# Tanh-gated causal cross-attention followed by a tanh-gated SiLU feed-forward block

A Trainium2 kernel in raw Bass, and a series of changes to it. Each change is traced through the code, then its result is given.

The first half walks 16 units of batch and head group in 32 periods, each covering two heads and 13 key tiles. In a period PE writes scores into PSUM banks, ScalarE turns them into a ring of eight `probs` slots with `Exp`, and PE multiplies those with V into `ps_o`; VectorE meanwhile takes row maxima for later periods, adds finished attention into `x_sb`, and computes layer-norm statistics. SP loads keys, stacked operands and weight slices, and Pool builds masks and copies V. The second half runs the feed-forward network per batch with weights split into high and low parts. Hand-counted semaphores order the engines, and `exp_done`, `pv_done`, `max_read` and `ot_ready` start with credits for buffers that are free at the outset.

## The inputs

The reference program's inputs, by name, type and shape:

~~~text
x: float32 [4, 512, 512]
ctx_2048: float32 [4, 1601, 512]
g_xattn: float32 [1]
g_ffn: float32 [1]
L0_ffn_w_gate: float32 [512, 2048]
L0_ffn_w_up: float32 [512, 2048]
L0_ffn_w_down: float32 [2048, 512]
~~~

## The kernel

This version passes the check below. Parts that the changes do not touch are left out, as marked.

~~~python
from contextlib import ExitStack
import concourse.bass as bass
from concourse import mybir
F32 = mybir.dt.float32
F32R = mybir.dt.float32r
BF16 = mybir.dt.bfloat16
F16 = mybir.dt.float16
U32 = mybir.dt.uint32
ALU = mybir.AluOpType
ACT = mybir.ActivationFunctionType
AX = mybir.AxisListType
P = 128
HEADS = 16
HD = 32
EPS = 1e-5
MASKED = -1e30
S_BANKS = 2
M_BANKS = 3
P_RING = 8
def gated_cross_attention_ffn(nc, x, ctx_kv, g_xattn, g_ffn, w_gate, w_up, w_down, out):
    B, SQ, D = x.shape
    SK = ctx_kv.shape[1]
    INNER = w_gate.shape[1]
    QT = SQ // P
    HG = P // HD
    G = D // P
    UNITS = B * G
    KT = -(-SK // P)
    KLAST = SK - (KT - 1) * P
    SHIFT = SK - SQ
    SKP = SK + SK % 2
    SCALE = float(HD) ** -0.5
    VW = HD + 1
    def q_start(kt):
        return max(0, (P * kt - SHIFT) // 2 * 2)
    def key_rows(kt):
        return KLAST if kt == KT - 1 else P
    MASKW = P + 2
# ... lines 39 to 52 left out
    CHUNKS = [(t, a, w) for t in range(QT) for a, w in max_chunks(t)]
    NCH = len(CHUNKS)
    PER_T = [len(max_chunks(t)) for t in range(QT)]
    EXPS = 2 * KT
    GROUPS = -(-KT // 4)
    TG = GROUPS + 1
    STACK_DMAS = 2 * 3 * 2
    SCAN = G * INNER // 8
# ... lines 61 to 63 left out
    with ExitStack() as outer:
        def sem(name):
            return outer.enter_context(nc.semaphore(name))
        def keep(name, shape, dt=F32):
            return outer.enter_context(nc.sbuf_tensor(name, shape, dt))
# ... lines 69 to 77 left out
        mean = keep("mean", [P, B, QT])
        rstd = keep("rstd", [P, B, QT])
        w_raw = keep("w_raw", [P, 3, SCAN])
        inv_scale = keep("inv_scale", [P, 3])
        w_scale = keep("w_scale", [P, 3])
        w_loaded = [sem(f"w_loaded{i}") for i in range(3)]
        ln_chain = sem("ln_chain")
        rstd_ready = sem("rstd_ready")
        gates_loaded = sem("gates_loaded")
        tanh_ready = sem("tanh_ready")
        x_loaded = [sem("x_loaded_first"), sem("x_loaded_rest")]
        sp_passed = sem("sp_passed")
        pool_passed = sem("pool_passed")
        dve_passed = sem("dve_passed")
        NORM_LINKS = 14
        def norm_stats(dve, turn, b):
            done = [NORM_LINKS * turn]
            v, y, t = (w[:, :] for w in (var, root, tmp_s))
            def link(ins):
                ins.then_inc(ln_chain, 1)
                done[0] += 1
                dve.wait_ge(ln_chain, done[0])
            for n in range(QT):
                xs = x_sb[:, :, n, :].rearrange("p (b g) d -> p b g d", b=B)[:, b]
                last = dve.bn_stats(stats[:, n, :], xs)
            link(last)
            dve.sem_inc(dve_passed, 1)
            for n in range(QT):
                last = dve.bn_aggr(mv[:, n, :], stats[:, n, :])
            link(last)
            dve.tensor_copy(mean[:, b, :], mv[:, :, 0])
            link(dve.tensor_scalar(v, mv[:, :, 1], EPS, None, ALU.add))
            link(dve.reciprocal(t, v))
            link(dve.tensor_scalar(t.bitcast(U32), t.bitcast(U32), 1, None, ALU.logical_shift_right))
            link(dve.tensor_scalar(y, t, 0.97 * 2.0 ** 63.5, None, ALU.mult))
            for step in range(3):
                link(dve.tensor_tensor(t, y, y, ALU.mult))
                link(dve.scalar_tensor_tensor(t, t, -0.5, v, ALU.mult, ALU.mult))
                if step < 2:
                    link(dve.scalar_tensor_tensor(y, t, 1.5, y, ALU.add, ALU.mult))
            dve.scalar_tensor_tensor(rstd[:, b, :], t, 1.5, y, ALU.add, ALU.mult).then_inc(rstd_ready, 1)
        JB = INNER // SQ
        M = 4
        PIECES = 6 * JB
        ORDER = [(0, 0), (0, 1), *((j - k // 2, k) for j in range(1, JB) for k in range(3)), (JB - 1, 2)]
        w_rest = sem("w_rest")
        def load_piece(sp, q):
            j, kind, half = *ORDER[q // 2], q % 2
            if q >= 3:
                sp.wait_ge(w_rest, q - 2)
            dst = w_raw[:, q % 3, :].rearrange("p (a n) -> p a n", a=2)
            if kind < 2:
                w = (w_gate, w_up)[kind].rearrange("(c p) n -> p c n", p=P)
                src = w[:, 2 * half:2 * half + 2, SQ * j:SQ * j + SQ]
            else:
                src = w_down[SQ * j:SQ * j + SQ, :].rearrange("(p m) d -> p m d", m=M)[:, 2 * half:2 * half + 2, :]
            sp.dma_start(dst, src).then_inc(w_loaded[q % 3], 16)
        with ExitStack() as ctx:
            def sb(name, shape, dt=F32):
                return ctx.enter_context(nc.sbuf_tensor(name, shape, dt))
            def pb(name, shape, dt=F32):
                return ctx.enter_context(nc.psum_tensor(name, shape, dt))
# ... lines 140 to 197 left out
            LOOPS = UNITS // 2 - 1
            def all_periods(eng, period):
                period(0, 0, True, 2)
                with eng.Fori(0, LOOPS) as it:
                    for c in range(1, 4):
                        period(it, c, True, 2)
                    period(it + 1, 0, True, 2)
                for c in range(1, 4):
                    period(LOOPS, c, False, 3 - c)
            CUTS = [0, 2, 4, 5, 8, 11, 14, 17, 19, 21, 23, 24, 25, 26]
            def chunks_at(p, c, kt, left):
                if isinstance(p, int) and p == 0:
                    return [(1 + i // (2 * NCH), 1 + i // (2 * NCH), i % (2 * NCH)) for i in range(4 * kt, 4 * kt + 4)]
                return [(p + 2, (c + 2) % 4, i) for i in range(CUTS[kt], CUTS[kt + 1])] if left == 2 else []
            def score_bank(kt, hh, left):
                return ps_s[hh] if left == 2 or (kt + left) % 2 == 1 else ps_max[hh]
            START_BANKS = [ps_t, ps_m, ps_s[0], ps_s[1], ps_t]
            START_CHUNKS = {14: 0, 17: 1, 20: 2, 22: 3, 24: 4}
            def turn_bank(v, i):
                return START_BANKS[i] if isinstance(v, int) and v < 2 else ps_t
            def max_reads_before(p, i):
                n = 2 * NCH
                last = i - M_BANKS if i >= M_BANKS else (n - 1 - (n - 1 - i) % M_BANKS) - n
                return n * p + last + 1 + M_BANKS
            TURN_STEPS = {0: {8: 0, 10: 1, 12: 2}, 1: {1: 3, 3: 4}}
            def join_step(p):
                return 7 if isinstance(p, int) and p == 0 else 0
            def row_steps(p):
                return (9, 10) if isinstance(p, int) and p == 0 else (4, 5)
            @block.sync
            def _(sp):
# ... lines 229 to 231 left out
                def load_kv(b, g, par):
                    src = ctx_v[b, g]
                    sp.dma_start(kv_sb[:, par, 0:KT - 1, :],
                                 src[0:(KT - 1) * P, :].rearrange("(t p) d -> p t d", p=P)
                                 ).then_inc(kv_loaded[par], 16)
                    sp.dma_start(kv_sb[0:KLAST, par, KT - 1, :], src[(KT - 1) * P:SK, :]
                                 ).then_inc(kv_loaded[par], 16)
                def load_x(b):
                    for g in range(G):
                        sp.dma_start(x_sb[:, b * G + g, :, :], x_v[:, b, g]).then_inc(x_loaded[min(b, 1)], 16)
                def scan_weights(n):
                    if not (isinstance(n, int) and n == 0):
                        sp.wait_ge(scan_read, 3 * n)
                        sp.sem_inc(sp_passed, 1)
                    for i, w in enumerate((w_gate, w_up, w_down)):
                        src = w.rearrange("a n -> (a n)").rearrange("(p n k) -> n p k", p=P, k=SCAN)
                        sp.dma_start(w_raw[:, i, :], src[n]).then_inc(scan_loaded, 16)
                def fill_stacks(v, par, r):
                    if not (isinstance(v, int) and v < 2):
                        sp.wait_ge(s_ready, EXPS * (2 * (v - 2) + r + 1))
                    for done, stack, parts in ((TG - 1, k_stack, (kT_hi, kT_hi, kT_lo)),
                                               (TG, q_stack, (qT_hi, qT_lo, qT_hi))):
                        sp.wait_ge(lo_ready, TG * v + done)
                        for j in (2 * r, 2 * r + 1):
                            for n, part in enumerate(parts):
                                sp.dma_start(stack[HD * n:HD * n + HD, 4 * par + j, :].bitcast(F32),
                                             part[HD * j:HD * j + HD, :].bitcast(F32)
                                             ).then_inc(stack_loaded[2 * par + r], 16)
                def free_kv(v):
                    sp.wait_ge(t_ready, TG * v + GROUPS)
                    sp.sem_inc(sp_passed, 1)
                    sp.wait_ge(v_ready, 2 * (v + 1))
                    sp.sem_inc(sp_passed, 1)
                load_kv(0, 0, 0)
# ... lines 266 to 273 left out
                fill_stacks(1, 1, 0)
                def period(it, c, more, left):
                    par, r = c // 2, c % 2
                    u = 2 * it + par
                    if r == 0 and (more or c == 0):
                        fill_stacks(u + 1, 1 - par, 1)
                    if c == 1:
                        scan_weights(it)
                    if r == 1 and more:
                        free_kv(u + 1)
                        if c == 1:
                            load_kv((it + 1) // 2, 2 * ((it + 1) % 2) + 1, 1)
                        else:
                            load_kv(((it + 2) // 2) % B, 2 * ((it + 2) % 2), 0)
                        fill_stacks(u + 2, par, 0)
                all_periods(sp, period)
                sp.wait_ge(scan_read, 24)
                for q in range(3):
                    load_piece(sp, q)
                sp.wait_ge(kv_loaded[0], 32 * (UNITS // 2 + 1))
            @block.gpsimd
            def _(pool):
                pool.memset(ident[:, :], 0.0)
                pool.memset(ident_b[:, :], 0.0)
                pool.memset(kT_hi[:, SK:SKP].bitcast(F32), 0.0)
                pool.memset(kT_lo[:, SK:SKP].bitcast(F32), 0.0)
                pool.memset(mask_k[:, :], 0.0)
                pool.memset(mask_q[:, :], 0.0).then_inc(consts_zero, 1)
                pool.wait_ge(consts_zero, 1)
                for m in (ident, ident_b):
                    pool.affine_select(out=m[:, :], in_=m[:, :], compare_op=ALU.not_equal, fill=1.0,
                                       base=0, pattern=[[-1, P]], channel_multiplier=1)
                pool.affine_select(out=mask_k[:, :], in_=mask_k[:, :], compare_op=ALU.is_gt, fill=MASKED,
                                   base=0, pattern=[[1, MASKW]], channel_multiplier=-1)
                pool.affine_select(out=mask_q[:, :], in_=mask_q[:, :], compare_op=ALU.is_gt, fill=MASKED,
                                   base=0, pattern=[[-1, P]], channel_multiplier=1).then_inc(consts_ready, 1)
                pool.memset(v_ones[:, :, :, :, :], 1.0)
                pool.memset(oT[:, :, :], 0.0).then_inc(consts_zero, 1)
                def copy_v(v, loads, par):
                    pool.wait_ge(kv_loaded[par], 32 * loads)
                    if not (isinstance(v, int) and v < 2):
                        pool.wait_ge(pv_done, 2 * EXPS * (v - 1) + P_RING)
                    pool.sem_inc(pool_passed, 1)
                    pool.tensor_copy(v_ones[:, par, 0:KT - 1, :, 0:HD],
                                     kv_sb[:, par, 0:KT - 1, :].rearrange("p t (h d) -> p t h d", h=HG)
                                     ).then_inc(v_ready, 1)
                    pool.tensor_copy(v_ones[0:KLAST, par, KT - 1, :, 0:HD],
                                     kv_sb[0:KLAST, par, KT - 1, :].rearrange("p (h d) -> p h d", h=HG)
                                     ).then_inc(v_ready, 1)
                pool.wait_ge(consts_zero, 2)
                copy_v(0, 1, 0)
                def period(it, c, more, left):
                    par = c // 2
                    if c == 0 or (c == 2 and more):
                        copy_v(2 * it + par + 1, it + 1 + par, 1 - par)
                all_periods(pool, period)
                pool.wait_ge(amax_ready, 1)
                pool.partition_all_reduce(amax_all[:, :], amax[:, :], P, bass.bass_isa.ReduceOp.max
                                          ).then_inc(amax_shared, 1)
            @block.scalar
            def _(act):
                act.sem_inc(exp_done, S_BANKS)
                act.sem_inc(o_copied, 1)
                act.wait_ge(gates_loaded, 32)
# ... lines 338 to 345 left out
                def copy_row(p, c, hh):
                    act.wait_ge(row_ready, 2 * p + hh + 1)
                    act.activation(q_stack[3 * HD:3 * HD + 1, 2 * c + hh, :], ps_m[3 * HD:3 * HD + 1, :],
                                   ACT.Copy).then_inc(row_copied, 1)
# ... lines 350 to 359 left out
                for hh in range(2):
                    copy_row(0, 0, hh)
                def period(it, c, more, left):
                    p = 4 * it + c
                    u = 2 * it + c // 2
                    for kt in range(KT):
                        K, w = key_rows(kt), SQ - q_start(kt)
                        for hh in range(2):
                            e = 2 * kt + hh
                            act.wait_ge(s_ready, EXPS * p + e + 1)
                            act.wait_ge(pv_done, EXPS * p + e + 1)
                            act.activation(probs[0:K, (EXPS * c + e) % P_RING, 0:w], score_bank(kt, hh, left)[0:K, 0:w],
                                           ACT.Exp, scale=SCALE).then_inc(exp_done, 1)
                        if kt == 0:
                            if not (isinstance(p, int) and p == 0):
                                copy_o(p - 1, (c + 3) % 4)
                        if more and kt in TURN_STEPS[c % 2]:
                            if TURN_STEPS[c % 2][kt] == 0:
                                for r in range(2):
                                    act.wait_ge(stack_loaded[2 * (1 - c // 2) + r],
                                                16 * STACK_DMAS * (it + 1 + c // 2))
                            round_hi(u + 2, TURN_STEPS[c % 2][kt])
                        if left and kt in row_steps(p):
                            copy_row(p + 1, (c + 1) % 4, row_steps(p).index(kt))
                all_periods(act, period)
                copy_o(4 * LOOPS + 3, 3)
            @block.vector
            def _(dve):
                dve.sem_inc(max_read, M_BANKS)
                dve.memset(ps_o[:, :], 0.0)
                dve.memset(k_stack[3 * HD:3 * HD + 1, :, :].bitcast(F32), 1.0).then_inc(ones_row, 1)
                def unit_norms(turn, b):
                    dve.wait_ge(rstd_ready, turn + 1)
                    for dst, src in ((mean_u, mean), (rstd_u, rstd)):
                        dve.tensor_copy(
                            dst[:, :, :].rearrange("p (b g) t -> p b g t", b=B)[:, b],
                            src[:, b, :].unsqueeze(1).to_broadcast([P, G, QT])
                            ).then_inc(unit_stats, 1)
                def norm_q(v, par, tiles):
                    for t in tiles:
                        last = dve.tensor_scalar(xq[:, par, t, :], x_sb[:, v, t, :], mean_u[:, v, t:t + 1],
                                                 rstd_u[:, v, t:t + 1], ALU.subtract, ALU.mult)
                    if QT - 1 in tiles:
                        last.then_inc(xq_ready, 1)
                def rest_lo(v, i):
                    dve.wait_ge(hi_ready, TG * v + i + 1)
                    if i < GROUPS:
                        s = slice(512 * i, min(SK, 512 * i + 512))
                        dve.tensor_tensor(kT_lo[:, s], turn_bank(v, i)[:, 0:s.stop - s.start], kT_hi[:, s].bitcast(F32),
                                          ALU.subtract).then_inc(lo_ready, 1)
                    else:
                        dve.tensor_tensor(qT_lo[:, :], turn_bank(v, i)[:, :], qT_hi[:, :].bitcast(F32),
                                          ALU.subtract).then_inc(lo_ready, 1)
# ... lines 413 to 417 left out
                def join_max(p, c):
                    dve.wait_ge(max_read, 2 * NCH * (p + 1) + M_BANKS)
                    n, t = PER_T[0], PER_T.index(PER_T[-1])
                    dve.tensor_reduce(neg_max[:, c % 2, :, 0:t],
                                      max_part[:, c % 2, :, 0:n * t].rearrange("p h (t n) -> p h t n", n=n),
                                      AX.X, ALU.max, negate=True).then_inc(neg_ready, 1)
                    dve.tensor_reduce(neg_max[:, c % 2, :, t:QT],
                                      max_part[:, c % 2, :, n * t:NCH].rearrange("p h (t n) -> p h t n", t=QT - t),
                                      AX.X, ALU.max, negate=True).then_inc(neg_ready, 1)
                def add_attention(p, c, u):
                    o = ps_m[:, :].rearrange("p (t w) -> p t w", t=QT)
                    dve.wait_ge(ot_ready, p + 3)
                    dve.reciprocal(den_inv[:, :, :], o[:, :, HD:HD + 65:64]).then_inc(tail_chain, 1)
                    dve.wait_ge(tail_chain, 2 * p + 1)
                    for hh in range(2):
                        last = dve.scalar_tensor_tensor(
                            att[:, :, hh, :], o[:, :, 64 * hh:64 * hh + HD], tanhs[:, 0:1],
                            den_inv[:, :, hh:hh + 1].to_broadcast([P, QT, HD]), ALU.mult, ALU.mult)
                    last.then_inc(tail_chain, 1)
                    dve.wait_ge(tail_chain, 2 * p + 2)
                    xs = x_sb[:, u, :, 64 * (c % 2):64 * (c % 2) + 64]
                    dve.tensor_tensor(xs, xs, att[:, :, :, :].rearrange("p t h d -> p t (h d)"),
                                      ALU.add).then_inc(x_added, 1)
                for i in range(GROUPS):
                    rest_lo(0, i)
                dve.wait_ge(x_loaded[0], 16 * G)
                norm_stats(dve, 0, 0)
                unit_norms(0, 0)
                dve.wait_ge(unit_stats, 2)
                norm_q(0, 0, range(QT))
                rest_lo(0, GROUPS)
                for i in range(2 * NCH):
                    read_max(0, 0, i)
                    if i < QT:
                        norm_q(1, 1, (i,))
                    if i in START_CHUNKS:
                        rest_lo(1, START_CHUNKS[i])
                join_max(0, 0)
                dve.wait_ge(tanh_ready, 1)
                NORM_STEPS = [4, 6, 7, 9]
                def read_scan(n, i):
                    dve.wait_ge(scan_loaded, 48 * (n + 1))
                    dve.tensor_reduce(amax_part[:, i, n, :], w_raw[:, i, :], AX.X, ALU.max,
                                      apply_absolute_value=True).then_inc(scan_read, 1)
                def join_scans():
                    dve.wait_ge(scan_read, 24)
                    dve.tensor_reduce(amax[:, :], amax_part[:, :, :, 0], AX.X, ALU.max).then_inc(amax_ready, 1)
                def weight_scales():
                    dve.wait_ge(amax_shared, 1)
                    dve.tensor_scalar(amax[:, :], amax_all[:, :], 1e-30, None, ALU.max).then_inc(scale_chain, 1)
                    dve.wait_ge(scale_chain, 1)
                    dve.tensor_scalar(pow2[:, :].bitcast(U32), amax[:, :].bitcast(U32), 0x7F800000, None,
                                      ALU.bitwise_and).then_inc(scale_chain, 1)
                    dve.wait_ge(scale_chain, 2)
                    dve.tensor_scalar(inv_scale[:, :], pow2[:, :], 2.0 ** -14, None, ALU.mult
                                      ).then_inc(scale_chain, 1)
                    dve.wait_ge(scale_chain, 3)
                    dve.reciprocal(w_scale[:, :], inv_scale[:, :]).then_inc(scale_chain, 1)
                def period(it, c, more, left):
                    p = 4 * it + c
                    u = 2 * it + c // 2
                    if c == 2 and not more:
                        join_scans()
                    if c == 3 and not more:
                        weight_scales()
                        norm_stats(dve, LOOPS + 1, B - 2)
                    for kt in range(KT):
                        if left and kt == join_step(p):
                            join_max(p + 1, (c + 1) % 4)
                        for chunk in chunks_at(p, c, kt, left):
                            read_max(*chunk)
                        if kt == 2:
                            prev = 2 * it - 1 if c == 0 else 2 * it + (c - 1) // 2
                            if not (isinstance(p, int) and p == 0):
                                add_attention(p - 1, (c + 3) % 4, prev)
                        if more and kt in TURN_STEPS[c % 2]:
                            rest_lo(u + 2, TURN_STEPS[c % 2][kt])
                        if c % 2 == 0 and more and kt in NORM_STEPS:
                            if kt == NORM_STEPS[0]:
                                dve.wait_ge(unit_stats, 2 * ((it + 1) // 2 + 1) if not isinstance(it, int) else 2)
                            norm_q((u + 2) % UNITS, c // 2, (NORM_STEPS.index(kt),))
                        if c == 1 and kt in (6, 8, 10):
                            read_scan(it, (6, 8, 10).index(kt))
                        if c == 3 and more and kt == 8:
                            dve.wait_ge(x_loaded[1], 16 * G * (B - 1))
                            norm_stats(dve, it + 1, (it + 1) % B)
                            unit_norms(it + 1, (it + 1) % B)
                all_periods(dve, period)
                add_attention(4 * LOOPS + 3, 3, 2 * LOOPS + 1)
            @block.tensor
            def _(pe):
                pe.sem_inc(pv_done, P_RING)
                pe.sem_inc(ot_ready, 2)
                pe.wait_ge(consts_ready, 1)
                pe.wait_ge(ones_row, 1)
                def turn(v, loads, par, i):
                    bank = turn_bank(v, i)
                    if not (isinstance(v, int) and v < 2):
                        pe.wait_ge(lo_ready, TG * v + i)
                    elif i == TG - 1 or v == 1:
                        pe.wait_ge(lo_ready, TG * v + 1 if i == TG - 1 else TG)
                    if i < GROUPS:
                        pe.wait_ge(kv_loaded[par], 32 * loads)
                        for t in range(4 * i, min(KT, 4 * i + 4)):
                            K = key_rows(t)
                            last = pe.transpose(bank[:, P * (t % 4):P * (t % 4) + K], kv_sb[0:K, par, t, :],
                                                ident[0:K, 0:K])
                    else:
                        pe.wait_ge(xq_ready, v + 1)
                        for t in range(QT):
                            last = pe.transpose(bank[:, P * t:P * t + P], xq[:, par, t, :], ident[:, :])
                    last.then_inc(t_ready, 1)
                def score_max(p, c, i):
                    hh, n = i // NCH, i % NCH
                    t, a, w = CHUNKS[n]
                    bank = ps_max[i % M_BANKS]
                    pe.wait_ge(max_read, max_reads_before(p, i))
                    masked = n + 1 == NCH or CHUNKS[n + 1][0] != t
                    last = pe.matmul(bank[:, 0:w], q_stack[0:3 * HD, 2 * c + hh, P * t:P * t + P],
                                     k_stack[0:3 * HD, 2 * c + hh, a:a + w], start=True, stop=True)
                    if masked:
                        last = pe.matmul(bank[:, w - P:w], ident_b[:, :], mask_q[:, :], start=False, stop=True,
                                         skip_group_check=True)
                    last.then_inc(max_scored, 1)
                def max_row(p, c, hh):
                    pe.wait_ge(neg_ready, 2 * (p + 1))
                    for t in range(QT):
                        last = pe.matmul(ps_m[3 * HD:3 * HD + 1, P * t:P * t + P], neg_max[:, c % 2, hh, t:t + 1],
                                         ident_b[:, :], start=True, stop=True)
                    last.then_inc(row_ready, 1)
                def score(p, c, kt, hh, left):
                    K, q0, slot = key_rows(kt), q_start(kt), 2 * c + hh
                    bank = score_bank(kt, hh, left)
                    e = 2 * kt + hh
                    if left == 2 or (left == 1 and e < 4):
                        pe.wait_ge(exp_done, EXPS * p + e + 1)
                        if left == 1 and e == 2:
                            pe.wait_ge(max_read, 8 * NCH * (LOOPS + 1) + M_BANKS)
                    else:
                        pe.wait_ge(exp_done, EXPS * p + e - 1)
# ... lines 558 to 564 left out
                    last.then_inc(s_ready, 1)
                def values(p, c, kt, hh, unit=None):
                    K, q0, e = key_rows(kt), q_start(kt), 2 * kt + hh
                    pe.wait_ge(exp_done, EXPS * p + e + 1 + S_BANKS)
# ... lines 569 to 579 left out
                                            ident[0:64 + VW, 0:64 + VW])
                    last.then_inc(ot_ready, 1)
                for i in range(TG):
                    turn(0, 1, 0, i)
                pe.wait_ge(stack_loaded[0], 16 * STACK_DMAS)
                for i in range(2 * NCH):
                    score_max(0, 0, i)
                    if i in START_CHUNKS:
                        turn(1, 1, 1, START_CHUNKS[i])
                pe.wait_ge(lo_ready, 2 * TG)
                max_row(0, 0, 0)
                pe.wait_ge(row_copied, 1)
                max_row(0, 0, 1)
                def period(it, c, more, left):
                    p = 4 * it + c
                    u = 2 * it + c // 2
                    first = isinstance(p, int) and p == 0
                    if left == 2:
                        if first:
                            pe.wait_ge(stack_loaded[1], 16 * STACK_DMAS)
                        else:
                            pe.wait_ge(stack_loaded[(c + 2) % 4], 16 * STACK_DMAS * (it + 1 + c // 2))
                    for kt in range(KT):
                        chunks = chunks_at(p, c, kt, left)
                        half = len(chunks) // 2
                        if kt == 0:
                            pe.wait_ge(row_copied, 2 * (p + 1))
                        score(p, c, kt, 0, left)
                        for chunk in chunks[:half]:
                            if first and chunk[0] == 2 and chunk[2] == 0:
                                pe.wait_ge(stack_loaded[2], 16 * STACK_DMAS)
                            score_max(*chunk)
                        score(p, c, kt, 1, left)
                        if more and kt in TURN_STEPS[c % 2]:
                            turn(u + 2, it + 2, c // 2, TURN_STEPS[c % 2][kt])
                        if kt == 2 and not first:
                            turn_o(p - 1, (c + 3) % 4)
                        if left and kt == row_steps(p)[0]:
                            if not first:
                                pe.wait_ge(x_added, p)
                            max_row(p + 1, (c + 1) % 4, 0)
                        if left and kt == row_steps(p)[1]:
                            pe.wait_ge(row_copied, 2 * (p + 1) + 1)
                            max_row(p + 1, (c + 1) % 4, 1)
                        for hh in range(2):
                            if kt > 0:
                                values(p, c, kt - 1, hh, u)
                            elif not first:
                                values(p - 1, (c + 3) % 4, KT - 1, hh)
                        for chunk in chunks[half:]:
                            if first and chunk[0] == 2 and chunk[2] == 0:
                                pe.wait_ge(stack_loaded[2], 16 * STACK_DMAS)
                            score_max(*chunk)
                all_periods(pe, period)
                p = 4 * LOOPS + 3
                for hh in range(2):
                    values(p, 3, KT - 1, hh)
                pe.wait_ge(x_added, p)
                turn_o(p, 3)
        with ExitStack() as ctx:
            def sb(name, shape, dt=F32):
                return ctx.enter_context(nc.sbuf_tensor(name, shape, dt))
            def pb(name, shape, dt=F32):
                return ctx.enter_context(nc.psum_tensor(name, shape, dt))
            IT = JB * M
            X_SCALE = 256.0
            HID_SCALE = 2.0 ** -50
# ... lines 647 to 693 left out
            def raw(q):
                return w_raw[:, q % 3, :].rearrange("p (a n) -> p a n", a=2)
            def pieces_after(i):
                j, m = i // M, i % M
                q = 4 + 6 * j + 2 * (m - 1)
                return range(q, q + 2) if m < 3 and 4 <= q < PIECES else ()
# ... lines 700 to 704 left out
            def is_batch(b, n):
                return isinstance(b, int) and b == n
            XT_BANKS = [ps_g[0], ps_u[0], ps_g[1], ps_u[1]]
            @block.sync
            def _(sp):
                for q in range(3, PIECES):
                    load_piece(sp, q)
                def store(b):
                    for t in range(QT):
                        sp.wait_ge(y_ready, QT * b + t + 1)
                        sp.sem_inc(sp_passed, 1)
                        xv = x_sb[:, :, t, :].rearrange("p (b g) d -> p b g d", b=B)
                        sp.dma_start(out_v[b, t].rearrange("p (g d) -> p g d", g=G), xv[:, b]).then_inc(y_stored, 16)
                with sp.Fori(0, B) as b:
                    store(b)
                sp.wait_ge(y_stored, 16 * B * QT)
            @block.scalar
            def _(act):
                def split(q):
                    kind, hi, _lo = weights_of(q)
                    act.wait_ge(w_loaded[q % 3], 16 * (q // 3 + 1))
                    act.activation(hi, raw(q), ACT.Copy, scale=w_scale[:, kind:kind + 1]).then_inc(w_round, 1)
                def turned_hi(b):
                    for c in range(G):
                        act.wait_ge(xt_turned, G * b + c + 1)
                        if c == 0 and not is_batch(b, 0):
                            act.wait_ge(up_ready, IT * b)
                        act.activation(xT_hi[:, c, :], XT_BANKS[c][:, :], ACT.Copy, scale=X_SCALE
                                       ).then_inc(xt_hi_ready, 1)
                def batch(b):
                    first = is_batch(b, 0)
                    if first:
                        for q in (0, 1):
                            split(q)
                        turned_hi(0)
                        for q in (2, 3):
                            split(q)
                        act.wait_ge(factors, 2)
                    for i in range(IT):
                        n = IT * b + i
                        s = i % 2
                        act.wait_ge(gate_ready, n + 1)
                        if not (first and i < 2):
                            act.wait_ge(hid_ready, n - 1)
                        act.activation(silu[:, s, :], ps_g[s][:, :], ACT.Tanh, scale=tanh_scale[:, 0:1]
                                       ).then_inc(tanh_done, 1)
                        act.wait_ge(hid_ready, n + 1)
                        if i % M == 0 and not (first and i == 0):
                            act.wait_ge(kept_ready, JB * b + i // M)
                        act.activation(mag[:, i % M, :], hid[:, s, :], ACT.Abs).then_inc(mag_ready, 1)
                        act.activation(hid_hi[:, i % M, :], hid[:, s, :], ACT.Copy).then_inc(hid_hi_ready, 1)
                        if first:
                            for q in pieces_after(i):
                                split(q)
                    if not is_batch(b, B - 1):
                        turned_hi(b + 1)
                all_batches(act, batch)
            @block.vector
            def _(dve):
                def norm_tokens(b, tiles):
                    if 0 in tiles and not is_batch(b, 0):
                        dve.wait_ge(xt_turned, G * b)
                    for t in tiles:
                        dve.tensor_scalar(xn[:, t, :, :],
                                          x_sb[:, :, t, :].rearrange("p (b g) d -> p b g d", b=B)[:, b],
                                          mean[:, b, t:t + 1], rstd[:, b, t:t + 1], ALU.subtract, ALU.mult).then_inc(xn_ready, 1)
                def turned_lo(b):
                    for c in range(G):
                        dve.wait_ge(xt_hi_ready, G * b + c + 1)
                        dve.scalar_tensor_tensor(xT_lo[:, c, :], XT_BANKS[c][:, :], X_SCALE, xT_hi[:, c, :],
                                                 ALU.mult, ALU.subtract).then_inc(xt_lo_ready, 1)
                def split(q):
                    kind, hi, lo = weights_of(q)
                    dve.wait_ge(w_round, q + 1)
                    dve.scalar_tensor_tensor(lo, raw(q), w_scale[:, kind:kind + 1], hi, ALU.mult, ALU.subtract
                                             ).then_inc(w_rest, 1)
# ... lines 781 to 808 left out
                def add_down(b, tiles):
                    for t in tiles:
                        dve.wait_ge(down_ready, QT * b + t + 1)
                        xv = x_sb[:, :, t, :].rearrange("p (b g) d -> p b g d", b=B)[:, b]
                        dve.scalar_tensor_tensor(xv, ps_d[t][:, :].rearrange("p (g d) -> p g d", g=G),
                                                 out_scale[:, 0:1], xv, ALU.mult, ALU.add).then_inc(y_ready, 1)
                def batch(b):
                    first = is_batch(b, 0)
# ... lines 817 to 823 left out
                    for i in range(IT):
# ... lines 825 to 827 left out
                        dve.scalar_tensor_tensor(silu[:, s, :], silu[:, s, :], 1.0, ps_g[s][:, :],
                                                 ALU.add, ALU.mult).then_inc(silu_ready, 1)
                        dve.wait_ge(silu_ready, n + 1)
                        dve.wait_ge(up_ready, n + 1)
                        if not (first and i < 2):
                            dve.wait_ge(hid_lo_ready, n - 1)
                        dve.scalar_tensor_tensor(hid[:, s, :], silu[:, s, :], HID_SCALE, ps_u[s][:, :],
                                                 ALU.mult, ALU.mult).then_inc(hid_ready, 1)
                        dve.wait_ge(hid_hi_ready, n + 1)
                        dve.tensor_tensor(hid_lo[:, i % M, :], hid[:, s, :], hid_hi[:, i % M, :],
                                          ALU.subtract).then_inc(hid_lo_ready, 1)
                        if first:
                            for q in pieces_after(i):
                                split(q)
                        if first and i == STATS_TILE:
                            norm_stats(dve, LOOPS + 2, B - 1)
                        if not first and i in ADD_TILES:
                            add_down(b - 1, ADD_TILES[i])
                        if not is_batch(b, B - 1) and i in NORM_TILES:
                            norm_tokens(b + 1, NORM_TILES[i])
                        if i == IT - 1 and not is_batch(b, B - 1):
                            turned_lo(b + 1)
                        if i % M == M - 1:
                            select(JB * b + i // M)
                STATS_TILE = 10
                ADD_TILES = {2: (0, 1), 4: (2,), 5: (3,)}
                NORM_TILES = {12: (0, 1), 13: (2, 3)}
                dve.tensor_scalar(tanh_scale[:, :], inv_scale[:, 0:1], 0.5 / X_SCALE, None, ALU.mult
                                  ).then_inc(factors, 1)
                dve.tensor_scalar(out_scale[:, :], inv_scale[:, 0:1], inv_scale[:, 1:2],
                                  0.5 / (X_SCALE * X_SCALE * HID_SCALE), ALU.mult, ALU.mult).then_inc(factors, 1)
                dve.wait_ge(factors, 2)
                dve.tensor_scalar(out_scale[:, :], out_scale[:, :], inv_scale[:, 2:3], tanhs[:, 1:2],
                                  ALU.mult, ALU.mult).then_inc(factors, 1)
                dve.wait_ge(factors, 3)
                all_batches(dve, batch)
                add_down(B - 1, range(QT))
            @block.tensor
            def _(pe):
                def down(b, j, behind=None):
                    k = JB * b + j
                    pe.wait_ge(kept_ready, k + 1)
# ... lines 870 to 886 left out
                def turn_x(b):
                    pe.wait_ge(xn_ready, QT * (b + 1))
                    for c in range(G):
                        if not is_batch(b, 0):
                            pe.wait_ge(hid_ready if c % 2 else silu_ready, IT * b - 1 + c // 2)
                        for t in range(QT):
                            last = pe.transpose(XT_BANKS[c][:, P * t:P * t + P], xn[:, t, c, :], ident[:, :])
                        last.then_inc(xt_turned, 1)
                def batch(b):
# ... lines 896 to 899 left out
                    for i in range(IT):
# ... lines 901 to 903 left out
                        if first and m == 0:
                            pe.wait_ge(w_rest, 6 * j + 2 - (2 if j else 0))
                        for w_hi, w_lo, bank, read, ready in ((wg_hi, wg_lo, ps_g[s], silu_ready, gate_ready),
                                                              (wu_hi, wu_lo, ps_u[s], hid_ready, up_ready)):
                            if not (first and i < 2):
                                pe.wait_ge(read, n - 1)
                            if first and m == 0 and bank is ps_u[0]:
                                pe.wait_ge(w_rest, 6 * j + 4 - (2 if j else 0))
                            cols = slice(SQ * j + m, SQ * j + SQ, M)
                            for c in range(G):
# ... lines 914 to 927 left out
_INS = ["x", "ctx_2048", "g_xattn", "g_ffn", "L0_ffn_w_gate", "L0_ffn_w_up", "L0_ffn_w_down"]
def kernel(**inputs):
# ... lines 930 to 935 left out
    for name in _INS:
        a = _np.ascontiguousarray(inputs[name])
        arrays[f"in_{name}_dram"] = a
        args.append(nc.dram_tensor(f"in_{name}_dram", a.shape, _mybir.dt.from_np(a.dtype), kind="ExternalInput").ap())
    shape = _np.asarray(inputs["x"]).shape
    y = nc.dram_tensor("out_0_dram", shape, _mybir.dt.float32, kind="ExternalOutput").ap()
# ... lines 942 to 945 left out
~~~

## The check

Each version is built for the chip and then run in the instruction-level simulator with its race detector on. The run must end, and the outputs must be finite and agree with the reference within bounds. A version can fail by a data race (a PSUM bank conflict among them), a semaphore race, a deadlock, NaN or inf, wrong values, a read of memory that it has not written, or a refusal by the build. The simulator fills memory that was never written with NaN and refuses most reads of bytes that still belong to an earlier tile.

## Change 1, to the kernel above

~~~diff
--- before.py
+++ after.py
@@ -321,6 +321,7 @@
                                      kv_sb[0:KLAST, par, KT - 1, :].rearrange("p (h d) -> p h d", h=HG)
                                      ).then_inc(v_ready, 1)
                 pool.wait_ge(consts_zero, 2)
+                pool.memset(k_stack[3 * HD:3 * HD + 1, :, :].bitcast(F32), 1.0).then_inc(ones_row, 1)
                 copy_v(0, 1, 0)
                 def period(it, c, more, left):
                     par = c // 2
~~~

The change adds a Pool `memset` of the ones row of `k_stack`, which increments `ones_row`, and keeps the DVE `memset` of that row. Two things are to be checked: whether the Pool and DVE writes to row `3 * HD` of `k_stack` are ordered against each other, and whether PE's `ones_row` wait at 1 covers every write to the row that `score` reads.

Pool's stream in front of the new `memset` waits on `consts_zero` at 1 and then at 2, and both increments come from Pool itself, on the `mask_q` and `oT` memsets. DVE opens with `dve.sem_inc(max_read, M_BANKS)`, the `ps_o` memset and its own memset of `k_stack[3 * HD:3 * HD + 1, :, :]`, with no wait before any of them. Both memsets cover partition 96 over all slots. Neither engine has waited on something the other raised, so the two writes to the same bytes are unordered: a write-write race.

`ones_row` now receives two increments against `pe.wait_ge(ones_row, 1)`. Whichever memset finishes first satisfies that wait, so it does not cover both writes. This second gap is likely met later, because `ones_row` receives its second increment only when the second of the memsets finishes.

Both memsets store 1.0, so on a chip the row would hold the same bytes in either order; the race detector's rule is what is broken.

Verdict: it fails with a data race.

Result: the version failed with a data race.

~~~text
RaceCondition: Single-core race (core 0)
WRITE(k_stack) without proper synchronization with prior op WRITE(k_stack) which is DVE instruction #2, but this WRITE is only synchronized with DVE instructions through #0.
Prior Instruction I-1461 : DVE Memset out=[dt.float32@k_stack_set+1230336:[[12816, 1], [1, 12816]]] mode=Const constant=1065353216  update:S[ones_row]++1
Current Instruction I-366 :  PL Memset wait:S[consts_zero]>=2 out=[dt.float32@k_stack_set+1230336:[[12816, 1], [1, 12816]]] mode=Const constant=1065353216  update:S[ones_row]++1
~~~

## Change 2, to the kernel above

~~~diff
--- before.py
+++ after.py
@@ -89,9 +89,10 @@
         sp_passed = sem("sp_passed")
         pool_passed = sem("pool_passed")
         dve_passed = sem("dve_passed")
-        NORM_LINKS = 14
-        def norm_stats(dve, turn, b):
-            done = [NORM_LINKS * turn]
+        NORM_PARTS = QT + 4
+        NORM_LINKS = [0] * QT + [1, 6, 9, 12, 14]
+        def norm_part(dve, turn, b, i):
+            done = [NORM_LINKS[-1] * turn + NORM_LINKS[i]]
             v, y, t = (w[:, :] for w in (var, root, tmp_s))
             def link(ins):
                 ins.then_inc(ln_chain, 1)
@@ -240,9 +241,8 @@
                     for g in range(G):
                         sp.dma_start(x_sb[:, b * G + g, :, :], x_v[:, b, g]).then_inc(x_loaded[min(b, 1)], 16)
                 def scan_weights(n):
-                    if not (isinstance(n, int) and n == 0):
-                        sp.wait_ge(scan_read, 3 * n)
-                        sp.sem_inc(sp_passed, 1)
+                    sp.wait_ge(scan_read, 3 * n + 3)
+                    sp.sem_inc(sp_passed, 1)
                     for i, w in enumerate((w_gate, w_up, w_down)):
                         src = w.rearrange("a n -> (a n)").rearrange("(p n k) -> n p k", p=P, k=SCAN)
                         sp.dma_start(w_raw[:, i, :], src[n]).then_inc(scan_loaded, 16)
@@ -287,7 +287,7 @@
                             load_kv(((it + 2) // 2) % B, 2 * ((it + 2) % 2), 0)
                         fill_stacks(u + 2, par, 0)
                 all_periods(sp, period)
-                sp.wait_ge(scan_read, 24)
+                sp.wait_ge(scan_read, 24 + 3)
                 for q in range(3):
                     load_piece(sp, q)
                 sp.wait_ge(kv_loaded[0], 32 * (UNITS // 2 + 1))
@@ -321,6 +321,8 @@
                                      kv_sb[0:KLAST, par, KT - 1, :].rearrange("p (h d) -> p h d", h=HG)
                                      ).then_inc(v_ready, 1)
                 pool.wait_ge(consts_zero, 2)
+                pool.memset(k_stack[3 * HD:3 * HD + 1, :, :].bitcast(F32), 1.0).then_inc(ones_row, 1)
+                pool.wait_ge(ones_row, 1)
                 copy_v(0, 1, 0)
                 def period(it, c, more, left):
                     par = c // 2
@@ -387,7 +389,7 @@
             def _(dve):
                 dve.sem_inc(max_read, M_BANKS)
                 dve.memset(ps_o[:, :], 0.0)
-                dve.memset(k_stack[3 * HD:3 * HD + 1, :, :].bitcast(F32), 1.0).then_inc(ones_row, 1)
+                dve.sem_inc(scan_read, 3)
                 def unit_norms(turn, b):
                     dve.wait_ge(rstd_ready, turn + 1)
                     for dst, src in ((mean_u, mean), (rstd_u, rstd)):
@@ -441,7 +443,8 @@
                 for i in range(GROUPS):
                     rest_lo(0, i)
                 dve.wait_ge(x_loaded[0], 16 * G)
-                norm_stats(dve, 0, 0)
+                for i in range(NORM_PARTS):
+                    norm_part(dve, 0, 0, i)
                 unit_norms(0, 0)
                 dve.wait_ge(unit_stats, 2)
                 norm_q(0, 0, range(QT))
@@ -460,7 +463,7 @@
                     dve.tensor_reduce(amax_part[:, i, n, :], w_raw[:, i, :], AX.X, ALU.max,
                                       apply_absolute_value=True).then_inc(scan_read, 1)
                 def join_scans():
-                    dve.wait_ge(scan_read, 24)
+                    dve.wait_ge(scan_read, 24 + 3)
                     dve.tensor_reduce(amax[:, :], amax_part[:, :, :, 0], AX.X, ALU.max).then_inc(amax_ready, 1)
                 def weight_scales():
                     dve.wait_ge(amax_shared, 1)
@@ -480,7 +483,8 @@
                         join_scans()
                     if c == 3 and not more:
                         weight_scales()
-                        norm_stats(dve, LOOPS + 1, B - 2)
+                        for i in range(NORM_PARTS):
+                            norm_part(dve, LOOPS + 1, B - 2, i)
                     for kt in range(KT):
                         if left and kt == join_step(p):
                             join_max(p + 1, (c + 1) % 4)
@@ -498,9 +502,13 @@
                             norm_q((u + 2) % UNITS, c // 2, (NORM_STEPS.index(kt),))
                         if c == 1 and kt in (6, 8, 10):
                             read_scan(it, (6, 8, 10).index(kt))
-                        if c == 3 and more and kt == 8:
-                            dve.wait_ge(x_loaded[1], 16 * G * (B - 1))
-                            norm_stats(dve, it + 1, (it + 1) % B)
+                        if c == 3 and more and 0 <= kt - 3 < NORM_PARTS:
+                            if kt == 3:
+                                dve.wait_ge(x_loaded[1], 16 * G * (B - 1))
+                                dve.wait_ge(x_added, p)
+                                dve.sem_inc(dve_passed, 1)
+                            norm_part(dve, it + 1, (it + 1) % B, kt - 3)
+                        if c == 3 and more and kt == 3 + NORM_PARTS:
                             unit_norms(it + 1, (it + 1) % B)
                 all_periods(dve, period)
                 add_attention(4 * LOOPS + 3, 3, 2 * LOOPS + 1)
@@ -509,7 +517,6 @@
                 pe.sem_inc(pv_done, P_RING)
                 pe.sem_inc(ot_ready, 2)
                 pe.wait_ge(consts_ready, 1)
-                pe.wait_ge(ones_row, 1)
                 def turn(v, loads, par, i):
                     bank = turn_bank(v, i)
                     if not (isinstance(v, int) and v < 2):
@@ -586,6 +593,7 @@
                     score_max(0, 0, i)
                     if i in START_CHUNKS:
                         turn(1, 1, 1, START_CHUNKS[i])
+                pe.wait_ge(ones_row, 1)
                 pe.wait_ge(lo_ready, 2 * TG)
                 max_row(0, 0, 0)
                 pe.wait_ge(row_copied, 1)
@@ -840,7 +848,8 @@
                             for q in pieces_after(i):
                                 split(q)
                         if first and i == STATS_TILE:
-                            norm_stats(dve, LOOPS + 2, B - 1)
+                            for part in range(NORM_PARTS):
+                                norm_part(dve, LOOPS + 2, B - 1, part)
                         if not first and i in ADD_TILES:
                             add_down(b - 1, ADD_TILES[i])
                         if not is_batch(b, B - 1) and i in NORM_TILES:
~~~

The change replaces `norm_stats` with calls of `norm_part` spread over steps, offsets `scan_read` by 3, moves the ones-row `memset` to Pool, and delays PE's `ones_row` wait. Two things are to be checked: whether each `norm_part` call issues exactly the links that `NORM_LINKS` counts on `ln_chain`, and whether every `scan_read` threshold still matches the reads of `w_raw` it guards.

The first hunk replaces the header and the start of `done`; the body below `def link(ins):` stays and never looks at `i`. Every call thus runs four `bn_stats`, four `bn_aggr` and the whole root: 1 + 1 + 4 + 3 + 3 + 2 = 14 links. `NORM_LINKS` gives starting counts 0, 0, 0, 0, 1, 6, 9, 12 for the eight parts, as if each part issued a slice.

Part 0 starts at 0 and leaves `ln_chain` at 14. Part 1 also starts at 0, so after its `bn_stats` the wait is for 1, long met. `bn_aggr` then reads `stats[:, 0, :]` with no effective wait on the `bn_stats` that has just rewritten it. The Trainium skill's VectorE page says that a read straight after a write on the same engine is unsafe unless a semaphore or an intervening operation separates the two. Three later `bn_stats` stand in between for this slice, but the race detector asks for a semaphore; the steps through `t` and `y` read what the operation directly in front wrote, behind waits that are just as empty.

`scan_read` is consistent: DVE adds 3 at the start, `scan_weights` waits `3 * n + 3`, and 24 reads reach 27. The break is the race on `stats`.

Verdict: it fails with a data race.

Result: the version failed with a data race.

~~~text
RaceCondition: Single-core race (core 0)
READ(stats) without proper synchronization with prior op WRITE(stats) which is DVE instruction #28, but this READ is only synchronized with DVE instructions through #26.
Prior Instruction I-1511 : DVE BNStats out=[dt.float32@stats_set:[[24, 128], [1, 6]]] in=[dt.float32@x_sb_set:[[8192, 128], [512, 4], [1, 128]]] 
Current Instruction I-1517 : DVE BNStatsAggregate out=[dt.float32@mv_set:[[8, 128], [1, 2]]] in=[dt.float32@stats_set:[[24, 128], [1, 6]]] 
~~~

## Change 3, to the kernel above

~~~diff
--- before.py
+++ after.py
@@ -509,7 +509,6 @@
                 pe.sem_inc(pv_done, P_RING)
                 pe.sem_inc(ot_ready, 2)
                 pe.wait_ge(consts_ready, 1)
-                pe.wait_ge(ones_row, 1)
                 def turn(v, loads, par, i):
                     bank = turn_bank(v, i)
                     if not (isinstance(v, int) and v < 2):
~~~

The change removes PE's wait for `ones_row` at the start of its stream, leaving the DVE `memset` of the ones row and its increment in place. Two things are to be checked: whether PE's remaining waits order the `memset` of `k_stack` row `3 * HD` before the first matmul that reads it, and whether they order the `memset` of `ps_o` before the first `values`.

DVE issues the `ps_o` memset and then the memset of `k_stack[3 * HD:3 * HD + 1, :, :]` before any `rest_lo`. `score_max` contracts `0:3 * HD`, rows 0 to 95, so row 96 is left to `score`, first called in `period(0, 0, True, 2)`. Ahead of that PE executes `pe.wait_ge(lo_ready, 2 * TG)`, a wait for 10. Those ten increments are `rest_lo(0, 0)` to `rest_lo(0, 4)` and `rest_lo(1, 0)` to `rest_lo(1, 4)`, all DVE instructions behind the memsets. `max_row` further waits for `neg_ready` at 2, raised by DVE in `join_max`. The Trainium skill's PSUM page makes the VectorE queue strict FIFO and fires an attached increment on completion, and dozens of DVE instructions separate the memset from the tenth increment. Row 96 has landed.

The `ps_o` memset stands still earlier in that queue. `values` first runs at kt = 1 of the same period, after the same `lo_ready` and `neg_ready` waits, and it also needs `exp_done` at 3, which follows the first `score`. The PE writes to `ps_o` therefore come after the memset.

Verdict: it passes the check.

Result: the version passed the check.
